# A change to a kernel

A Trainium2 kernel in raw Bass. Each change is traced through the code before it is run; then its result is given, and at the end why.

## The inputs

From the reference program:

~~~python
kernel_name = 'mk_prb_d1_jaxref_r8_4c99b2'
~~~

The reference program's inputs, by name, type and shape:

~~~text
L0_attn_x: float32 [8, 512, 128]
L0_attn_ln_w: float32 [128]
L0_attn_ln_b: float32 [128]
L0_attn_uv_w: float32 [640, 128]
L0_attn_uv_b: float32 [640]
L0_attn_gamma: float32 [2, 128]
L0_attn_beta: float32 [2, 128]
L0_attn_w: float32 [127]
L0_attn_o_w: float32 [128, 256]
L0_attn_o_b: float32 [128]
L0_ffn_W_router: float32 [128, 8]
L0_ffn_W_up: float32 [8, 128, 512]
L0_ffn_W_down: float32 [8, 512, 128]
L0_ffn_W_sh_up: float32 [128, 512]
L0_ffn_W_sh_down: float32 [512, 128]
~~~

## The kernel

This version passes the check below. Parts that the changes do not touch are left out, as marked.

~~~python
from contextlib import ExitStack
import numpy as np
import concourse.bass as bass
from concourse import mybir
from concourse.bass import ds
F32 = mybir.dt.float32
F32R = mybir.dt.float32r
I32 = mybir.dt.int32
ALU = mybir.AluOpType
ACT = mybir.ActivationFunctionType
AX = mybir.AxisListType
P = 128
B, T, D = 8, 512, 128
NT = B * T // P
TB = T // P
EU = 256
S = 128
HALF = S // 2
NE, H, TOPK = 8, 512, 2
HC = H // P
WREL = 127
EPS = 1e-5
# ... lines 23 to 29 stand in the diff
SPARE = 1 + TOPK * NT * P
RESULT_ROWS = SPARE + SLOT_TILES * P + NT * P
BIAS_W = T + (TB - 1) * P
# ... lines 33 to 39 stand in the diff
    c = np.zeros((P, C_W), np.float32)
# ... lines 41 to 47 stand in the diff
    c[:, C_COS:C_COS + T] = np.concatenate([np.cos(angle), np.cos(angle)])
    c[:, C_SIN:C_SIN + T] = np.concatenate([-np.sin(angle), np.sin(angle)])
    return c
def build(nc, x, ln_w, ln_b, uv_w, uv_b, gamma, beta, w, o_w, o_b,
          w_router, w_up, w_down, w_sh_up, w_sh_down, consts, out):
    x_v = x.rearrange("b (t p) d -> p (b t) d", p=P)
    out_v = out.rearrange("b (t p) d -> p (b t) d", p=P)
    slots_in = nc.dram_tensor("slots_in", (SLOT_TILES * P, ROW_W), F32).ap()
    results = nc.dram_tensor("results", (RESULT_ROWS, D), F32).ap()
    by_distance = nc.dram_tensor("by_distance", (P, 2 * T), F32).ap()
    slots_in_v = slots_in.rearrange("(s p) d -> p s d", p=P)
    results_v = results[1:SPARE].rearrange("(k n p) d -> p k n d", k=TOPK, p=P)
    with ExitStack() as ctx:
        def sb(name, shape, dt=F32):
            return ctx.enter_context(nc.sbuf_tensor(name, shape, dt))
# ... lines 63 to 67 left out
        ow = sb("ow", [P, 2 * D])
        shup_hi, shup_lo = sb("shup_hi", [P, H], F32R), sb("shup_lo", [P, H], F32R)
        shdn = sb("shdn", [P, HC, D])
        w_hi, w_lo = sb("w_hi", [P, 2, H], F32R), sb("w_lo", [P, 2, H], F32R)
        region = sb("region", [P, (B - 2) * TOPK * T])
        w_raw = region[:, 0:4 * H].rearrange("p (b h) -> p b h", b=4)
        wdn = sb("wdn", [P, NE, HC, D])
        x_all = sb("x_all", [P, NT, D])
        xs2 = sb("xs2", [P, TB, D])
        x2_hi, x2_lo = sb("x2_hi", [P, T], F32R), sb("x2_lo", [P, T], F32R)
        x1_hi, x1_lo = sb("x1_hi", [P, T], F32R), sb("x1_lo", [P, T], F32R)
        v = sb("v", [P, TB, EU])
        qk_hi, qk_lo = sb("qk_hi", [P, 2, T], F32R), sb("qk_lo", [P, 2, T], F32R)
        g = sb("g", [P, 2, T])
        kern = sb("kern", [P, TB, T])
# ... lines 83 to 85 left out
        cst = sb("cst", [P, C_COS])
        ident, below = cst[:, C_ID:C_ID + P], cst[:, C_LT:C_LT + P]
        ones = sb("ones", [P, P])
        zeros = sb("zeros", [P, ROW_W])
        w_sb = sb("w_sb", [P, WREL])
        N_ROWS = NT * ROW_W
        work = sb("work", [P, N_ROWS + 7680])
        def cut(at, shape):
            n = int(np.prod(shape))
            v = work[:, at:at + n]
            names = "abcd"[:len(shape)]
            return v.rearrange(f"p ({' '.join(names)}) -> p {' '.join(names)}", **dict(zip(names, shape)))
        xs1 = cut(0, (NT, ROW_W))
        silu_b, ut, vf = [cut(N_ROWS + k * 1024, (2, T)) for k in range(3)]
        vf = cut(N_ROWS + 2048, (TB, EU))
        rot1, rot2, sh = [cut(N_ROWS + k * 1024, (2, T)) for k in range(3, 6)]
        out_t = cut(N_ROWS + 6144, (T,))
        stage = cut(N_ROWS + 6656, (2, H))
        early = wdn[:, :, :, :].rearrange("p e c d -> p (e c d)")
        def early_cut(at, shape):
            n = int(np.prod(shape))
            names = "abcd"[:len(shape)]
# ... lines 108 to 116 stand in the diff
        lnb_row, uv_lnb = early_cut(1216, (P,)), early_cut(2176, (4, P))
        spare_g = g[:, :, :].rearrange("p t d -> p (t d)")
        uvt_v, lnb_bc = spare_g[:, 0:EU], spare_g[:, EU:EU + P]
        hid_t = cut(9344, (2, HC, PAIR * P))
        slot_y = cut(11392, (4, D))
        sx_hi, sx_lo = sb("sx_hi", [P, 2, PAIR * P], F32R), sb("sx_lo", [P, 2, PAIR * P], F32R)
        homes = [region[:, b * TOPK * T:(b + 1) * TOPK * T] for b in range(B - 2)]
        homes += [part[:, :, :].rearrange("p b h -> p (b h)").bitcast(F32) for part in (w_hi, w_lo)]
        picked = [home.rearrange("p (k t d) -> p k t d", k=TOPK, t=TB) for home in homes]
        slot_x = sb("slot_x", [P, 2, 2, ROW_W])
        row_sum, spare_row = sb("row_sum", [P, 8, 2]), sb("spare_row", [P, 2])
        dest = sb("dest", [P, 8], I32)
        mean_s, mean_d, var_s = sb("mean_s", [P, NT]), sb("mean_d", [P, NT]), sb("var_s", [P, NT])
        neg_mean, minus_half = sb("neg_mean", [P, NT]), sb("minus_half", [P, NT])
        shift, var_eps = sb("shift", [P, NT]), sb("var_eps", [P, NT])
        inv, per_var = sb("inv", [P, 2, NT]), sb("per_var", [P, NT])
# ... lines 133 to 136 left out
        gam, gam_sw = sb("gam", [P, 2]), sb("gam_sw", [P, 2])
        bet, bet_sw = sb("bet", [P, 2]), sb("bet_sw", [P, 2])
        wr = sb("wr", [P, NE])
        probs = sb("probs", [P, NT, NE])
        denom = sb("denom", [P, NT])
        weight = sb("weight", [P, TOPK, NT])
# ... lines 143 to 152 stand in the diff
              ("ident", "cst", "lnw", "lnb", "lnb_c", "cols", "turn_cols", "wr", "ob", "wide", "cos_sin", "uv", "ow", "x0", "x1", "x2", "x3", "w", "dist", "bias")}
        ld_shup = sem("ld_shup")
        ld_w = [sem(f"ld_w{i}") for i in range(4)]
        ld_wdn = sem("ld_wdn")
        zero_filled = sem("zero_filled")
        IN_FLIGHT = TOPK
# ... lines 159 to 166 left out
        stat_chain, route_chain = sem("stat_chain"), sem("route_chain")
# ... lines 168 to 170 left out
        slots_made, routed = sem("slots_made"), sem("routed")
# ... lines 172 to 183 left out
        ld_slots = [sem("ld_slots0"), sem("ld_slots1")]
        row_summed, dest_parts, dest_made, returning = sem("row_summed"), sem("dest_parts"), sem("dest_made"), sem("returning")
        returned = [sem(f"returned{i}") for i in range(4)]
        sx_turned, sx_hi_made, sx_lo_made, w_hi_made, w_lo_made = (
            sem("sx_turned"), sem("sx_hi_made"), sem("sx_lo_made"), sem("w_hi_made"), sem("w_lo_made"))
        up_done, relu_done, hid_a_made, hid_b_made, dn_done, y_made = (
            sem("up_done"), sem("relu_done"), sem("hid_a_made"), sem("hid_b_made"), sem("dn_done"), sem("y_made"))
# ... lines 191 to 195 left out
        RING = [("x1", 0), ("x2", 0), ("base", 0), ("bsw", 0), ("rt", 0)]
# ... lines 197 to 207 left out
        AT = {slot: n for n, slot in enumerate(RING)}
        def ring(name, b):
            return banks[AT[name, b] % 4]
        def ready(name, b):
            return AT[name, b] + 1
        P_AV, P_OUT, P_ROUTE = banks[4:6], banks[6], banks[7]
        P_SX, P_UP, P_Y = (banks[0], banks[7]), (banks[1:3], banks[3:5]), banks[5:7]
# ... lines 215 to 221 stand in the diff
            def back(self, lag):
                return Tile(self.looped, self.const - lag)
# ... lines 224 to 229 stand in the diff
                return not isinstance(self.looped, int) or 0 <= self.const < TILES
        def sequence_turns(eng, turn):
            for b in range(LAST):
                turn(b, b == 0, False, b)
        def expert_steps(eng, step, load=None):
            def several(turn, first, last=STEPS):
                at = Tile(turn, first)
                ids = load(at) if load else [None] * UNROLL
                for j in range(min(UNROLL, last - first)):
                    step(at.back(-j), j, ids[j])
            several(0, 0)
            with eng.Fori(0, IN_LOOP) as i:
                several(i * UNROLL, UNROLL)
            for first in range((IN_LOOP + 1) * UNROLL, STEPS, UNROLL):
                several(0, first)
        def fetch(eng, b, k):
            eng.dma_start(picked[b][:, k], results_v[:, k, b * TB:(b + 1) * TB, :]).then_inc(fetched[b], 16)
        @block.sync
        def _(sp):
            def load_rows(c, a, z):
                sp.dma_start(x_all[:, a:z, :], x_v[:, a:z, :]).then_inc(ld[f"x{c}"], 16)
            def cols(dst, src):
                sp.dma_start(dst, src, allow_slow_non_contiguous=True).then_inc(ld["cols"], 16)
            sp.dma_start(w_sb[:, :], w.rearrange("(a n) -> a n", a=1).broadcast_to([P, WREL])).then_inc(ld["w"], 16)
            load_rows(0, 0, FIRST)
            for dst, dst_sw, src in ((gam, gam_sw, gamma), (bet, bet_sw, beta)):
                for to, of in ((dst[:, :], src), (dst_sw[0:HALF, :], src[:, HALF:S]), (dst_sw[HALF:S, :], src[:, 0:HALF])):
                    sp.dma_start(to, of.rearrange("a s -> s a"), allow_slow_non_contiguous=True).then_inc(ld["turn_cols"], 16)
# ... lines 258 to 262 left out
            sp.dma_start(cos_sin[:, :, :], consts[:, C_COS:C_W].rearrange("p (a t) -> p a t", a=2)).then_inc(ld["cos_sin"], 16)
            sp.dma_start(vb_bc[:, :], uv_b[EU:2 * EU].rearrange("(a e) -> a e", a=1).broadcast_to([P, EU])).then_inc(ld["wide"], 16)
            load_rows(2, 12, 20)
            sp.wait_ge(ld["dist"], 16)
            shifted = bass.AP(by_distance.tensor, by_distance.offset + P - 1, [[2 * T - 1, P], [1, BIAS_W]])
            sp.dma_start(bias_t[:, :], shifted).then_inc(ld["bias"], 16)
            sp.dma_start(wr[:, :], w_router, allow_slow_non_contiguous=True).then_inc(ld["wr"], 16)
            load_rows(3, 20, NT)
            sp.dma_start(ob_c[:, :], o_b.rearrange("(p a) -> p a", a=1), allow_slow_non_contiguous=True).then_inc(ld["ob"], 16)
            sp.dma_start(shdn[:, :, :], w_sh_down.rearrange("(c p) d -> p c d", p=P)).then_inc(ld_shdn, 16)
            sp.wait_ge(zeros_set, 1)
            sp.dma_start(slots_in_v, zeros[:, :].unsqueeze(1).broadcast_to([P, SLOT_TILES, ROW_W])).then_inc(zero_filled, 16)
            sp.wait_ge(routed, 1)
            for e in range(0, NE, 2):
                sp.dma_start(wdn[:, e:e + 2], w_down[e:e + 2].rearrange("e (c p) d -> p e c d", p=P)).then_inc(ld_wdn, 16)
            ids = [sp.alloc_register(f"up_expert{k}") for k in range(UNROLL)]
            def owners(first, n):
                sp.load(ids[:n], owner[0:1, ds(first, n)])
                return [sp.snap(r, min_val=0, max_val=NE - 1) for r in ids[:n]]
# ... lines 282 to 288 stand in the diff
                sp.wait_ge(tokens_sent[lane], 16 * TOPK * NT // IN_FLIGHT)
            for j in range(2):
                load_slots(j, slice(PAIR * j, PAIR * j + PAIR))
            with sp.Fori(0, IN_LOOP) as i:
                experts = owners(i * UNROLL + UNROLL, UNROLL)
                for j in range(UNROLL):
                    sp.wait_ge(sx_turned, i * UNROLL + (j + 1))
                    sp.wait_ge(dest_made, i * (PAIR * UNROLL) + PAIR * (j + 1))
                    load_slots(j, ds(i * (PAIR * UNROLL) + PAIR * (j + 2), PAIR))
# ... lines 298 to 313 stand in the diff
            for b in range(B):
                sp.wait_ge(sum_made, b + 1)
                if b == LAST:
                    sp.wait_ge(mixed, START + B)
                sp.dma_start(out_v[:, b * TB:(b + 1) * TB, :], x_all[:, b * TB:(b + 1) * TB, :]).then_inc(stored, 16)
            sp.wait_ge(stored, B * 16)
        @block.scalar
        def _(act):
# ... lines 322 to 332 left out
            act.dma_start(lnb_row, ln_b.rearrange("(a h) -> a h", a=1).broadcast_to([P, D])).then_inc(ld["lnb"], 16)
            act.dma_start(lnb_c[:, :], ln_b.rearrange(as_col, a=1), allow_slow_non_contiguous=True).then_inc(ld["lnb_c"], 16)
            act.dma_start(ow_raw, o_w.rearrange("p (c e) -> p c e", c=2)).then_inc(ld["ow"], 16)
            act.dma_start(cst[:, C_LT:C_COS], consts[:, C_LT:C_COS]).then_inc(ld["cst"], 16)
# ... lines 337 to 343 left out
            def value_weights():
                act.wait_ge(uvw_made, 2)
                act.copy(uvt_v, banks[4][:, EU:2 * EU])
                act.wait_ge(ld["lnb_c"], 16)
                act.copy(lnb_bc, lnb_c[:, :].broadcast_to([P, P])).then_inc(lnb_made, 1)
            def output_weights():
                act.wait_ge(ow_turned, 1)
                act.copy(ow[:, :], banks[5][:, 0:2 * D]).then_inc(ow_made, 1)
            def norm(g):
                act.wait_ge(shift_made, {1: 1, 2: 2, 3: 2, 4: 2}.get(g, 3))
                for t in range(g * TB, g * TB + TB):
                    last = act.activation(xs1[:, t, X0:X0 + D], x_all[:, t, :], ACT.Identity, bias=shift[:, t:t + 1], scale=inv1[:, t:t + 1])
                last.then_inc(xs1_act, 1)
            def shared_weights_hi():
                act.wait_ge(ld_shup, 16)
                act.copy(shup_hi[:, :], stage[:, 0, :]).then_inc(shup_hi_made, 1)
            def routing_copied(g):
# ... lines 361 to 363 left out
                act.copy(route_xt[g % 2].rearrange("p t d -> p (t d)"), ring("rt", g)[:, :]).then_inc(rx_copied, 1)
# ... lines 365 to 371 left out
            def second_rows_hi(b):
                act.copy(x2_hi[:, :], of_ring("x2", b)).then_inc(x2_hi_made, 1)
            def first_rows_hi(b):
                act.copy(x1_hi[:, :], of_ring("x1", b)).then_inc(x1_hi_made, 1)
# ... lines 376 to 386 left out
            def v_silu(b):
                for n in range(2):
                    act.wait_ge(v_biased, START + b * 2 + (n + 1))
                    act.wait_ge(av_done, START + b * TB)
# ... lines 391 to 397 left out
            def shared_relu(b, c):
                product = of_ring(f"sh{c}", b)
                act.wait_ge(shdn_done, START + b * HC + (c - 1) if c >= 2 else START + b * HC)
                act.activation(sh[:, c % 2, :], product, ACT.Relu).then_inc(sh_relu, 1)
# ... lines 402 to 465 left out
            act.wait_ge(ld["ob"], 16)
            sequence_turns(act, turn)
            output_out(LAST - 1)
            act.wait_ge(mixed, START + LAST)
            def step(s, j, _):
                if s.exists():
# ... lines 472 to 490 stand in the diff
            output_out(LAST)
        @block.vector
        def _(dve):
            for s in (qk_made, qk_lo_made, mixed, g_made, kern_biased, x2_lo_made, x1_lo_made, v_biased, rot2_made):
                dve.sem_inc(s, START)
            count = {}
            def link(chain, ins):
                count[chain.name] = count.get(chain.name, 0) + 1
                ins.then_inc(chain, 1)
                dve.wait_ge(chain, count[chain.name])
# ... lines 501 to 503 left out
            dve.memset(ends[:, :, :], 0.0)
# ... lines 505 to 509 left out
            def variances(tiles):
                dve.wait_ge(stat_chain, count[stat_chain.name])
                mean, apart, var = mean_s[:, tiles], mean_d[:, tiles], var_s[:, tiles]
                dve.tensor_tensor(mean, st[:, tiles, 1], st[:, tiles, 4], ALU.add)
                dve.tensor_tensor(apart, st[:, tiles, 1], st[:, tiles, 4], ALU.subtract)
                link(stat_chain, dve.tensor_tensor(var, st[:, tiles, 2], st[:, tiles, 5], ALU.add))
                dve.tensor_scalar(neg_mean[:, tiles], mean, -0.5, None, ALU.mult)
                dve.tensor_scalar(var, var, 1.0 / D, None, ALU.mult)
                link(stat_chain, dve.tensor_tensor(apart, apart, apart, ALU.mult))
                link(stat_chain, dve.scalar_tensor_tensor(var, apart, 0.25, var, ALU.mult, ALU.add))
                link(var_made, dve.tensor_scalar(var_eps[:, tiles], var, EPS, None, ALU.add))
                link(stat_chain, dve.reciprocal(per_var[:, tiles], var_eps[:, tiles]))
                link(stat_chain, dve.tensor_tensor(inv2[:, tiles], var, per_var[:, tiles], ALU.mult))
                count[var_made.name] += 1
                dve.tensor_scalar(inv2[:, tiles], inv2[:, tiles], EPS, None, ALU.add).then_inc(var_made, 1)
            statistics(0, 0, FIRST)
            variances(slice(0, FIRST))
            def first_norm(b):
                dve.wait_ge(inv_made, 1)
                for t in range(b * TB, b * TB + TB):
                    last = dve.tensor_scalar(xs1[:, t, X0:X0 + D], x_all[:, t, :], neg_mean[:, t:t + 1], inv1[:, t:t + 1],
                                             ALU.add, ALU.mult)
                last.then_inc(xs1_made, 1)
            def second_norm(b, first=False):
# ... lines 534 to 539 left out
                for t in range(TB):
                    n = b * TB + t
                    last = dve.tensor_scalar(xs2[:, t, :], xs1[:, n, X0:X0 + D], inv2[:, n:n + 1], None, ALU.mult)
                last.then_inc(xs2_made, 1)
            def second_rows_lo(b):
                dve.wait_ge(x2_hi_made, b + 1)
                dve.tensor_tensor(x2_lo[:, :], ring("x2", b)[:, :], x2_hi[:, :].bitcast(F32), ALU.subtract).then_inc(x2_lo_made, 1)
            def first_rows_lo(b):
                dve.wait_ge(x1_hi_made, b + 1)
                dve.tensor_tensor(x1_lo[:, :], ring("x1", b)[:, :], x1_hi[:, :].bitcast(F32), ALU.subtract).then_inc(x1_lo_made, 1)
            flat = "p t e -> p (t e)"
            every = [P, NT, NE]
            order = cst[:, C_ORDER:C_ORDER + NE].unsqueeze(1).broadcast_to(every)
            def select(k, which, p):
                link(route_chain, dve.tensor_reduce(weight[:, k, :], p, AX.X, ALU.max))
                link(route_chain, dve.tensor_tensor(prod, p, weight[:, k, :].unsqueeze(2).broadcast_to(every), ALU.is_equal))
                link(route_chain, dve.tensor_tensor(prod, prod, order, ALU.mult))
                link(route_chain, dve.tensor_reduce(best[:, k, :], prod, AX.X, ALU.max))
                link(route_chain, dve.tensor_tensor(which, prod, best[:, k, :].unsqueeze(2).broadcast_to(every), ALU.is_equal))
# ... lines 559 to 562 left out
            def routing_second():
                link(route_chain, dve.scalar_tensor_tensor(others.rearrange(flat), first.rearrange(flat), -2.0,
                                                           probs[:, :, :].rearrange(flat), ALU.mult, ALU.add))
                select(1, second, others)
                dve.tensor_tensor(chosen.rearrange(flat), first.rearrange(flat), second.rearrange(flat), ALU.add)\
                   .then_inc(chosen_made, 1)
            def routing_weights():
                dve.memset(sums, 0.0)
                link(route_chain, dve.tensor_tensor(denom[:, :], weight[:, 0, :], weight[:, 1, :], ALU.add))
                link(route_chain, dve.tensor_scalar(denom[:, :], denom[:, :], 1e-6, None, ALU.add))
                link(route_chain, dve.reciprocal(denom[:, :], denom[:, :]))
                for k, at in enumerate((0, SENT_W)):
                    dve.tensor_scalar(xs1[:, :, at], cst[:, C_ROW:C_ROW + NT], float(1 - SPARE + k * NT * P), None, ALU.add)
                    dve.tensor_tensor(xs1[:, :, at + 1], weight[:, k, :], denom[:, :], ALU.mult)
            def routing_counts():
                dve.wait_ge(counted, 1)
                dve.tensor_copy(place.rearrange(flat), P_ROUTE[:, 0:NT * NE])
                link(route_chain, dve.tensor_copy(sums[:, 0, 16:, :].rearrange(flat), P_ROUTE[:, NT * NE:2 * NT * NE]))
                for n in range(5):
                    src, dst, by = sums[:, n % 2], sums[:, (n + 1) % 2], 1 << n
                    link(route_chain, dve.tensor_tensor(dst[:, 16:16 + NT, :], src[:, 16:16 + NT, :],
# ... lines 584 to 613 stand in the diff
                dve.tensor_tensor(rot1, base_qk[:, 0], cos_sin[:, 0:1, :].broadcast_to([P, 2, T]), ALU.mult)\
                   .then_inc(rot1_made, 1)
                dve.wait_ge(base_made, START + b * 4 + 4)
                dve.tensor_tensor(rot2, base_qk[:, 1], cos_sin[:, 1:2, :].broadcast_to([P, 2, T]), ALU.mult)\
                   .then_inc(rot2_made, 1)
            def rotate_sum(b):
                dve.wait_ge(rot1_made, b + 1)
                dve.wait_ge(rot2_made, START + b + 1)
                dve.tensor_tensor(rot1, rot1, rot2, ALU.add).then_inc(qk_made, 1)
            def qk_split(b):
                dve.wait_ge(qk_hi_made, b + 1)
                dve.wait_ge(qk_made, START + b + 1)
                dve.tensor_tensor(qk_lo[:, :, :], rot1, qk_hi[:, :, :].bitcast(F32), ALU.subtract).then_inc(qk_lo_made, 1)
            def v_bias(b):
                dve.wait_ge(v_made, START + b * 2)
                for n in range(2):
                    dve.wait_ge(ring_ready, ready(f"v{n}", b))
                    dve.tensor_tensor(vf[:, 2 * n:2 * n + 2, :], ring(f"v{n}", b)[:, :].rearrange("p (t e) -> p t e", t=2),
                                      vb_bc[:, :].unsqueeze(1).broadcast_to([P, 2, EU]), ALU.add).then_inc(v_biased, 1)
            def kernel_square(b, j):
                dve.wait_ge(ring_ready, ready(f"qk{j}", b))
                if j == 0:
                    dve.wait_ge(av_done, START + b * TB)
                at = (TB - 1 - j) * P
                dve.scalar_tensor_tensor(kern[:, j, :], ring(f"qk{j}", b)[:, :], float(S) ** -0.5,
                                         bias_t[:, at:at + T], ALU.mult, ALU.add).then_inc(kern_biased, 1)
                dve.wait_ge(kern_biased, START + b * TB + (j + 1))
                dve.scalar_tensor_tensor(kern[:, j, :], kern[:, j, :], 0.0, kern[:, j, :],
                                         ALU.max, ALU.mult).then_inc(kern_made, 1)
            def gate(b):
                dve.wait_ge(out_acc, START + b)
                for n in range(2):
                    dve.wait_ge(av_done, START + b * TB + TB)
                    dve.wait_ge(ut_made, START + b * 2 + (n + 1))
                    dve.tensor_tensor(g[:, n, :], P_AV[n][:, :], ut[:, n, :], ALU.mult).then_inc(g_made, 1)
            def mix(b):
                rows = x_all[:, b * TB:(b + 1) * TB, :]
                if b == LAST:
                    dve.wait_ge(sum_made, B)
                dve.tensor_tensor(rows, rows, xs1[:, b * TB:(b + 1) * TB, X0:X0 + D], ALU.add).then_inc(rows_added, 1)
                dve.wait_ge(ring_ready, ready("fin", b))
                dve.wait_ge(rows_added, b + 1)
                dve.tensor_tensor(rows, ring("fin", b)[:, :].rearrange("p (t d) -> p t d", t=TB), rows, ALU.add).then_inc(mixed, 1)
            def shared_weights_lo():
                dve.wait_ge(shup_hi_made, 1)
                dve.tensor_tensor(shup_lo[:, :], stage[:, 0, :], shup_hi[:, :].bitcast(F32), ALU.subtract).then_inc(shup_lo_made, 1)
            def combine(b):
                rows = x_all[:, b * TB:(b + 1) * TB, :]
                dve.wait_ge(fetched[b], TOPK * 16)
                dve.tensor_tensor(rows, rows, picked[b][:, 0], ALU.add).then_inc(half_sum, 1)
                dve.wait_ge(half_sum, b + 1)
                dve.tensor_tensor(rows, rows, picked[b][:, 1], ALU.add).then_inc(sum_made, 1)
# ... lines 666 to 712 left out
            dve.scalar_tensor_tensor(uvw_lo[:, 512:UVC], banks[5][:, 0:UVC - 512], lnw_c[:, :], uvw_hi[:, 512:UVC].bitcast(F32),
                                     ALU.mult, ALU.subtract).then_inc(uvw_made, 1)
            second_rows_lo(0)
            dve.wait_ge(uv_copied, 2)
            dve.scalar_tensor_tensor(uvw_lo[:, 0:512], banks[4][:, :], lnw_c[:, :], uvw_hi[:, 0:512].bitcast(F32),
                                     ALU.mult, ALU.subtract).then_inc(uvw_made, 1)
            dve.wait_ge(ld["uv"], 3 * 16)
            dve.wait_ge(ld["lnb"], 16)
            by_lnb = lnb_row.unsqueeze(1).broadcast_to([P, 2, P])
            dve.tensor_tensor(uv_lnb[:, 0:2, :], uv_raw[:, 0:2, :], by_lnb, ALU.mult).then_inc(uvb_parts, 1)
            dve.tensor_tensor(uv_lnb[:, 2:4, :], uv_raw[:, 4:6, :], by_lnb, ALU.mult).then_inc(uvb_parts, 1)
            dve.wait_ge(uvb_parts, 2)
            dve.tensor_reduce(uvbias[:, :], uv_lnb, AX.X, ALU.add).then_inc(uvb_parts, 1)
            dve.wait_ge(ld["cols"], 4 * 16)
            dve.wait_ge(uvb_parts, 3)
            dve.tensor_tensor(uvbias[:, :], uvbias[:, :], uvb_c[:, :], ALU.add).then_inc(uvb_made, 1)
# ... lines 729 to 733 left out
            dve.tensor_tensor(vb_bc[:, :], banks[6][:, 0:EU], vb_bc[:, :], ALU.add).then_inc(vb_made, 1)
            dve.wait_ge(ld["cos_sin"], 16)
            rotate_base(0)
            rotate_sum(0)
            dve.wait_ge(vb_made, 1)
            dve.wait_ge(ld["cst"], 16)
            sequence_turns(dve, turn)
            gate(LAST - 1)
            mix(LAST - 1)
# ... lines 743 to 749 stand in the diff
                                      ALU.subtract).then_inc(w_lo_made, 1)
# ... lines 751 to 780 stand in the diff
            turn(LAST, False, True, LAST)
            for b in (0, 1, 2):
                combine(b)
            gate(LAST)
            for b in (3, 4, 5, 6, LAST):
                combine(b)
            mix(LAST)
        @block.gpsimd
        def _(pool):
            def root(to, of, tiles):
                pool.tensor_tensor(to[:, tiles], of[:, tiles], minus_half[:, tiles], ALU.pow).then_inc(inv_made, 1)
            def mean_shift(tiles, done):
                pool.wait_ge(inv_made, done)
                pool.tensor_tensor(shift[:, tiles], neg_mean[:, tiles], inv1[:, tiles], ALU.mult).then_inc(shift_made, 1)
# ... lines 795 to 799 left out
            pool.tensor_copy(dist_row[:, 0:top], w_sb[:, WREL - 1:WREL].broadcast_to([P, top]))
# ... lines 801 to 803 left out
            pool.tensor_copy(dist_row[:, low:2 * T], w_sb[:, 0:1].broadcast_to([P, 2 * T - low])).then_inc(dist_made, 1)
            pool.wait_ge(pads_set, 1)
            pool.wait_ge(var_made, 1)
            root(inv1, var_eps, slice(0, FIRST))
            pool.wait_ge(var_made, 2)
            root(inv2, inv2, slice(0, FIRST))
            pool.wait_ge(var_made, 3)
            root(inv1, var_eps, slice(FIRST, 8))
            mean_shift(slice(FIRST, 8), 3)
            pool.wait_ge(var_made, 4)
            root(inv2, inv2, slice(FIRST, 8))
            root(inv1, var_eps, slice(8, 20))
            mean_shift(slice(8, 20), 5)
            pool.wait_ge(var_made, 5)
            root(inv1, var_eps, slice(20, NT))
            mean_shift(slice(20, NT), 6)
            root(inv2, inv2, slice(8, 20))
            pool.wait_ge(var_made, 6)
            root(inv2, inv2, slice(20, NT))
# ... lines 823 to 825 left out
            for t in range(NT):
                for k in range(TOPK):
                    at = slice(k * 2, k * 2 + SENT_W)
                    lane, turns = (t * TOPK + k) % IN_FLIGHT, (t * TOPK + k) // IN_FLIGHT
                    if turns > 0:
                        pool.wait_ge(tokens_sent[lane], 16 * turns)
                    pool.indirect_dma_start(slots_in, bass.IndirectOffsetOnAxis(slot_i[:, k, t:t + 1], 0),
                                            xs1[:, t, at], None, element_offset=k * 2).then_inc(tokens_sent[lane], 16)
# ... lines 834 to 842 stand in the diff
                            pool.wait_ge(up_done, s.back(LAG_UP).plus(2, by=2))
                        pool.sem_inc(returning, 1)
                        pool.indirect_dma_start(results, bass.IndirectOffsetOnAxis(dest[:, at:at + 1], 0),
                                                slot_y[:, k, :], None).then_inc(returned[k], 16)
            expert_steps(pool, step)
        @block.tensor
        def _(pe):
            for s in (shdn_done, av_done, out_acc):
                pe.sem_inc(s, START)
            def product(dst, w_hi, w_lo, m_hi, m_lo, start=True, stop=True):
                pe.matmul(dst, w_hi, m_lo, start=start, stop=False)
                pe.matmul(dst, w_lo, m_hi, start=False, stop=False)
                return pe.matmul(dst, w_hi, m_hi, start=False, stop=stop)
# ... lines 856 to 871 left out
            def routing_logits(g):
                pe.wait_ge(rx_copied, g + 1)
                for t in range(TB):
                    n = (g * TB + t) * NE
                    last = pe.matmul(P_ROUTE[:, n:n + NE], route_xt[g % 2][:, t, :], wr[:, :], start=True, stop=True)
                last.then_inc(logits_made, 1)
            def routing_counted():
                pe.wait_ge(chosen_made, 1)
                picks = chosen.rearrange("p t e -> p (t e)")
                pe.matmul(P_ROUTE[:, 0:NT * NE], below, picks, start=True, stop=True)
                pe.matmul(P_ROUTE[:, NT * NE:2 * NT * NE], ones[:, :], picks, start=True, stop=True).then_inc(counted, 1)
# ... lines 883 to 886 left out
            def ring_free(name, b):
                if AT[name, b] >= 4:
                    by, of = RING[AT[name, b] - 4]
                    if by == "rt":
                        pe.wait_ge(rx_copied, of + 1)
                    else:
                        read, per, nth = READ[by]
                        pe.wait_ge(read, START + of * per + nth)
            def turned(name, b, made, row):
                sem, n = made
# ... lines 897 to 924 left out
            def values(b, j):
                pe.wait_ge(kern_made, b * TB + (j + 1))
# ... lines 927 to 1044 left out
            pe.wait_ge(ld_wdn, 16 * (NE // 2))
            id_regs = [pe.alloc_register(f"expert{k}") for k in range(UNROLL)]
            def load(s):
                first = s.back(LAG_DN)
                there = [k for k in range(UNROLL) if first.back(-k).exists()]
                regs = [id_regs[k] for k in there]
                pe.load(regs, owner[0:1, ds(first.back(-there[0]).plus(0), len(regs))])
                ids = dict(zip(there, [pe.snap(r, min_val=0, max_val=NE - 1) for r in regs]))
                return [ids.get(k) for k in range(UNROLL)]
            def step(s, j, dn_e):
                if s.exists():
# ... lines 1056 to 1062 stand in the diff
                if n.exists():
                    pe.wait_ge(sx_lo_made, n.plus(1))
# ... lines 1065 to 1074 stand in the diff
                if n.exists():
# ... lines 1076 to 1084 stand in the diff
                        last.then_inc(dn_done, 1)
            expert_steps(pe, step, load)
            pe.wait_ge(y_made, SLOT_TILES)
            turn(LAST, False, True, LAST)
            output(LAST)
            output_turned(LAST)
_INS = ["L0_attn_x", "L0_attn_ln_w", "L0_attn_ln_b", "L0_attn_uv_w", "L0_attn_uv_b", "L0_attn_gamma", "L0_attn_beta",
        "L0_attn_w", "L0_attn_o_w", "L0_attn_o_b", "L0_ffn_W_router", "L0_ffn_W_up", "L0_ffn_W_down",
        "L0_ffn_W_sh_up", "L0_ffn_W_sh_down"]
def kernel(**inputs):
# ... lines 1095 to 1106 left out
    args.append(nc.dram_tensor("out_0", (B, T, D), F32, kind="ExternalOutput").ap())
# ... lines 1108 to 1110 left out
~~~

## The check

Each version is built for the chip and then run in the instruction-level simulator with its race detector on. The run must end, and the outputs must be finite and agree with the reference within bounds. A version can fail by a data race, a semaphore race, a deadlock, NaN or inf, wrong values, a read of memory that it has not written, or a refusal by the build. The simulator fills memory that was never written with NaN and refuses most reads of bytes that still belong to an earlier tile. The race detector takes semaphore waits and drains, with what follows from them, as order. Queue order serves between TensorE's matmuls and transposes, except in the row-tile case below; on another engine it does not order a compute instruction's write after an earlier compute instruction's read, whatever the distance. It also counts as data races, when nothing orders them, two engines on one PSUM bank and 32-partition quadrant, reads included; two matmuls from different row tiles of one tiling mode into one bank and quadrant; and two Pool instructions in which different Q7 cores both read or both write the same 16 partitions, the cores being counted from each operand's start partition. A wait on an engine's compute instruction covers its earlier compute instructions. Most reads of SBUF or PSUM bytes last written under another tensor's name are refused, padding included.

## Change 1, to the kernel above

~~~diff
--- before.py
+++ after.py
@@ -23,7 +23,8 @@
 START = 1
 PAIR = 2
 TILES = (TOPK * NT * P + NE * (PAIR * P - 1)) // (PAIR * P)
-SLOT_TILES = PAIR * TILES
+FULL = (TOPK * NT + NE - 1) // PAIR
+SLOT_TILES = PAIR * FULL + TILES - FULL
 X0, ROW_W = 2, D + 4
 SENT_W = D + 2
 FIRST = 4
@@ -33,7 +34,7 @@
 UVC = 768
 BASE, BSW = 512, 640
 C_ID, C_LT, C_ORDER, C_ROW = 0, 128, 256, 264
-C_COS = C_ROW + SLOT_TILES
+C_COS = C_ROW + PAIR * TILES
 C_SIN = C_COS + T
 C_W = C_SIN + T
 def shape_constants():
@@ -41,7 +42,7 @@
     c[:, C_ID:C_ID + P] = np.eye(P)
     c[:, C_LT:C_LT + P] = np.triu(np.ones((P, P)), 1)
     c[:, C_ORDER:C_ORDER + NE] = NE - np.arange(NE)
-    c[:, C_ROW:C_ROW + SLOT_TILES] = SPARE + np.arange(P)[:, None] + P * np.arange(SLOT_TILES)[None, :]
+    c[:, C_ROW:C_ROW + PAIR * TILES] = SPARE + np.arange(P)[:, None] + P * np.arange(PAIR * TILES)[None, :]
     part = np.arange(HALF, dtype=np.float32) / np.float32(HALF)
     inv = np.power(10000.0, part.astype(np.float64)).astype(np.float32)
     angle = (np.arange(T, dtype=np.float32)[None, :] * inv[:, None]).astype(np.float64)
@@ -108,9 +109,9 @@
             return early[:, at:at + n].rearrange(f"p ({' '.join(names)}) -> p {' '.join(names)}", **dict(zip(names, shape)))
         others, first, second, chosen, prod, place = [early_cut(k * NT * NE, (NT, NE)) for k in range(6)]
         best = early_cut(1536, (TOPK, NT))
-        after = early_cut(1600, (TILES, NE))
-        sums = early_cut(2176, (2, 16 + NT, NE))
-        route_xt = early_cut(2944, (TB, D)), early_cut(3456, (TB, D))
+        after = early_cut(1600, (TILES, 2 * NE))
+        sums = early_cut(2240, (2, 16 + NT, NE))
+        route_xt = early_cut(3072, (TB, D)), early_cut(3584, (TB, D))
         dist_row = early[:, 0:2 * T]
         st = early_cut(1024, (NT, 6))
         uv_raw, ow_raw = early_cut(2944, (6, P)), early_cut(2944 + 768, (2, P))
@@ -143,10 +144,11 @@
         slot_f = sb("slot_f", [P, TOPK, NT])
         slot_i = sb("slot_i", [P, TOPK, NT], I32)
         tiles_i = sb("tiles_i", [P, NE], I32)
-        tiles_n = sb("tiles_n", [P, NE], I32)
-        ends = sb("ends", [P, 2, 4 + NE])
-        starts = sb("starts", [P, NE])
-        owner_f = sb("owner_f", [P, TILES])
+        parts_n = sb("parts_n", [P, 2 * NE], I32)
+        tail_at = sb("tail_at", [P, NE])
+        ends = sb("ends", [P, 2, 8 + 2 * NE])
+        starts, to_tail, in_pairs = sb("starts", [P, NE]), sb("to_tail", [P, NE]), sb("in_pairs", [P, NE])
+        owner_f, owner_n = sb("owner_f", [P, TILES]), sb("owner_n", [P, TILES])
         owner = sb("owner", [P, TILES], I32)
         banks = [bank(f"bank{i}") for i in range(8)]
         ld = {n: sem(f"ld_{n}") for n in
@@ -215,7 +217,7 @@
         LAG_UP, LAG_DN, LAG_BACK = 1, 2, 3
         STEPS = TILES + LAG_BACK
         UNROLL = 4
-        IN_LOOP = TILES // UNROLL - 1
+        IN_LOOP = FULL // UNROLL - 1
         class Tile:
             def __init__(self, looped, const):
                 self.looped, self.const = looped, const
@@ -224,6 +226,12 @@
             def plus(self, k, by=1):
                 k += by * self.const
                 return k if isinstance(self.looped, int) else self.looped * by + k
+            def parts(self):
+                return PAIR if not isinstance(self.looped, int) or self.const < FULL else 1
+            def part_count(self, k):
+                if not isinstance(self.looped, int):
+                    return self.plus(k, by=PAIR)
+                return k + PAIR * min(self.const, FULL) + max(self.const - FULL, 0)
             def is_at_least(self, n):
                 return not isinstance(self.looped, int) or self.const >= n
             def exists(self):
@@ -282,7 +290,8 @@
             def load_up(j, e):
                 sp.dma_start(w_raw[:, j % 4, :], w_up[ds(e, 1)].rearrange("a p h -> p (a h)")).then_inc(ld_w[j % 4], 16)
             def load_slots(j, at):
-                sp.dma_start(slot_x[:, j % 2], slots_in_v[:, at, :]).then_inc(ld_slots[j % 2], 16)
+                n = PAIR if not isinstance(at, slice) else at.stop - at.start
+                sp.dma_start(slot_x[:, j % 2, 0:n], slots_in_v[:, at, :]).then_inc(ld_slots[j % 2], 16)
             for j, e in enumerate(owners(0, UNROLL)):
                 load_up(j, e)
             for lane in range(IN_FLIGHT):
@@ -298,16 +307,18 @@
                     sp.wait_ge(w_lo_made, i * UNROLL + (j + 1))
                     load_up(j, experts[j])
             done = IN_LOOP * UNROLL
-            experts = owners(done + UNROLL, TILES - done - UNROLL)
             for s in range(done, TILES - 2):
+                if (s - done) % UNROLL == 0 and s + UNROLL < TILES:
+                    experts = owners(s + UNROLL, min(UNROLL, TILES - s - UNROLL))
                 sp.wait_ge(sx_turned, s + 1)
-                sp.wait_ge(dest_made, PAIR * (s + 1))
-                load_slots(s, slice(PAIR * (s + 2), PAIR * (s + 3)))
+                sp.wait_ge(dest_made, Tile(0, s).part_count(Tile(0, s).parts()))
+                n = Tile(0, s + 2)
+                load_slots(s, slice(n.part_count(0), n.part_count(n.parts())))
                 if s + UNROLL < TILES:
                     sp.wait_ge(w_lo_made, s + 1)
-                    load_up(s, experts[s - done])
+                    load_up(s, experts[(s - done) % UNROLL])
             for r in range(4):
-                sp.wait_ge(returned[r], 16 * ((TILES + 1 - r // PAIR) // 2))
+                sp.wait_ge(returned[r], 16 * (((TILES if r % PAIR == 0 else FULL) + 1 - r // PAIR) // 2))
             for b in range(B):
                 fetch(sp, b, 0)
                 fetch(sp, b, 1)
@@ -472,19 +483,20 @@
                     act.wait_ge(sx_turned, s.plus(1))
                     if s.is_at_least(2):
                         act.wait_ge(up_done, s.plus(-2, by=2))
-                    act.copy(sx_hi[:, j % 2, :], P_SX[j % 2][:, 0:PAIR * P]).then_inc(sx_hi_made, 1)
+                    act.copy(sx_hi[:, j % 2, 0:s.parts() * P], P_SX[j % 2][:, 0:s.parts() * P]).then_inc(sx_hi_made, 1)
                     act.wait_ge(ld_w[j % 4], s.back(j % 4).plus(16, by=4))
                     act.copy(w_hi[:, j % 2, :], w_raw[:, j % 4, :]).then_inc(w_hi_made, 1)
                 n, h = s.back(LAG_UP), (j - LAG_UP) % 2
                 if n.exists():
                     if n.is_at_least(2):
-                        act.wait_ge(dn_done, n.plus(-2, by=2))
+                        act.wait_ge(dn_done, n.back(1).part_count(0))
+                    width = n.parts() * P
                     for m in range(2):
                         act.wait_ge(up_done, n.plus(m + 1, by=2))
-                        act.activation(hid_t[:, h, 2 * m:2 * m + 2, :].rearrange("p c s -> p (c s)"), P_UP[h][m][:, :], ACT.Relu)\
-                           .then_inc(relu_done, 1)
+                        made = P_UP[h][m][:, :].rearrange("p (c s) -> p c s", c=2)[:, :, 0:width]
+                        act.activation(hid_t[:, h, 2 * m:2 * m + 2, 0:width], made, ACT.Relu).then_inc(relu_done, 1)
                     act.wait_ge(relu_done, n.plus(1, by=2))
-                    kept = hid_t[:, h, 0:2, :].rearrange("p c s -> p (c s)")
+                    kept = hid_t[:, h, 0:2, 0:width]
                     act.activation(kept, kept, ACT.Square).then_inc(hid_a_made, 1)
             expert_steps(act, step)
             turn(LAST, False, True, LAST)
@@ -584,30 +596,45 @@
                                                         src[:, 16 - by:16 - by + NT, :], ALU.add))
             run = sums[:, 1]
             def routing_tiles():
-                link(route_chain, dve.tensor_scalar(tiles_i[:, :], run[:, 15 + NT, :], float(PAIR * P - 1), None, ALU.add))
-                link(route_chain, dve.tensor_scalar(tiles_n[:, :], tiles_i[:, :], 8, None, ALU.logical_shift_right))
-                link(route_chain, dve.tensor_copy(ends[:, 0, 4:], tiles_n[:, :]))
-                for n in range(3):
+                pairs, odd = slice(0, NE), slice(NE, 2 * NE)
+                link(route_chain, dve.tensor_scalar(tiles_i[:, :], run[:, 15 + NT, :], float(P - 1), None, ALU.add))
+                link(route_chain, dve.tensor_scalar(tiles_i[:, :], tiles_i[:, :], 7, None, ALU.logical_shift_right))
+                link(route_chain, dve.tensor_scalar(parts_n[:, pairs], tiles_i[:, :], 1, None, ALU.logical_shift_right))
+                link(route_chain, dve.scalar_tensor_tensor(parts_n[:, odd], parts_n[:, pairs], -2.0, tiles_i[:, :], ALU.mult, ALU.add))
+                link(route_chain, dve.tensor_copy(ends[:, 0, 8:], parts_n[:, :]))
+                dve.tensor_scalar(in_pairs[:, :], ends[:, 0, 8:8 + NE], float(PAIR * P), None, ALU.mult)
+                for n in range(4):
                     src, dst, by = ends[:, n % 2], ends[:, (n + 1) % 2], 1 << n
-                    link(route_chain, dve.tensor_tensor(dst[:, 4:], src[:, 4:], src[:, 4 - by:4 - by + NE], ALU.add))
-                link(route_chain, dve.tensor_scalar(starts[:, :], ends[:, 1, 3:3 + NE], float(PAIR * P), None, ALU.mult))
+                    link(route_chain, dve.tensor_tensor(dst[:, 8:], src[:, 8:], src[:, 8 - by:8 - by + 2 * NE], ALU.add))
+                until = ends[:, 0]
+                dve.tensor_scalar(starts[:, :], until[:, 7:7 + NE], float(PAIR * P), None, ALU.mult)
+                link(route_chain, dve.tensor_scalar(tail_at[:, :], until[:, 7 + NE:7 + 2 * NE], float(FULL), float(P), ALU.min, ALU.mult))
+                link(route_chain, dve.scalar_tensor_tensor(to_tail[:, :], until[:, 7 + NE:7 + 2 * NE], float(P), tail_at[:, :], ALU.mult, ALU.add))
+                link(route_chain, dve.tensor_tensor(to_tail[:, :], to_tail[:, :], in_pairs[:, :], ALU.subtract))
+                link(route_chain, dve.tensor_tensor(to_tail[:, :], to_tail[:, :], starts[:, :], ALU.subtract))
             def routing_slots():
+                def of_expert(row):
+                    return row[:, :].unsqueeze(1).broadcast_to([P, NT, NE])
                 link(route_chain, dve.tensor_tensor(place, run[:, 15:15 + NT, :], place, ALU.add))
-                link(route_chain, dve.tensor_tensor(place, place,
-                                                    starts[:, :].unsqueeze(1).broadcast_to([P, NT, NE]), ALU.add))
+                link(route_chain, dve.tensor_tensor(others, place, of_expert(in_pairs), ALU.is_ge))
+                link(route_chain, dve.tensor_tensor(others, others, of_expert(to_tail), ALU.mult))
+                link(route_chain, dve.tensor_tensor(place, place, of_expert(starts), ALU.add))
+                link(route_chain, dve.tensor_tensor(place, place, others, ALU.add))
                 for k, which in enumerate((first, second)):
                     link(route_chain, dve.tensor_tensor(prod, place, which, ALU.mult))
                     link(route_chain, dve.tensor_reduce(slot_f[:, k, :], prod, AX.X, ALU.add))
                 dve.tensor_copy(slot_i[:, :, :].rearrange("p k t -> p (k t)"), slot_f[:, :, :].rearrange("p k t -> p (k t)"))\
                    .then_inc(slots_made, 1)
             def routing_owners():
-                link(route_chain, dve.tensor_scalar(ends[:, 0, 4:], ends[:, 1, 4:], float(PAIR * P), float(SPARE), ALU.mult, ALU.add))
-                row_of_tile = cst[:, C_ROW:C_ROW + SLOT_TILES].rearrange("p (n two) -> p n two", two=PAIR)[:, :, 0:1]
+                link(route_chain, dve.tensor_scalar(ends[:, 1, 8:], ends[:, 0, 8:], float(PAIR * P), float(SPARE), ALU.mult, ALU.add))
+                row_of_tile = cst[:, C_ROW:C_ROW + PAIR * TILES].rearrange("p (n two) -> p n two", two=PAIR)[:, :, 0:1]
                 link(route_chain, dve.tensor_tensor(
-                    after, row_of_tile.broadcast_to([P, TILES, NE]),
-                    ends[:, 0, 4:].unsqueeze(1).broadcast_to([P, TILES, NE]), ALU.is_ge))
+                    after, row_of_tile.broadcast_to([P, TILES, 2 * NE]),
+                    ends[:, 1, 8:].unsqueeze(1).broadcast_to([P, TILES, 2 * NE]), ALU.is_ge))
                 link(route_chain, dve.tensor_reduce(owner_f[:, :], after, AX.X, ALU.add))
-                dve.tensor_scalar(owner[:, :], owner_f[:, :], float(NE - 1), None, ALU.min).then_inc(routed, 1)
+                link(route_chain, dve.tensor_scalar(owner_f[:, :], owner_f[:, :], float(2 * NE - 1), None, ALU.min))
+                link(route_chain, dve.tensor_scalar(owner_n[:, :], owner_f[:, :], float(NE), float(-NE), ALU.is_ge, ALU.mult))
+                dve.tensor_tensor(owner[:, :], owner_f[:, :], owner_n[:, :], ALU.add).then_inc(routed, 1)
             def rotate_base(b):
                 dve.wait_ge(base_made, START + b * 4 + 2)
                 dve.wait_ge(qk_lo_made, START + b)
@@ -743,7 +770,8 @@
             def step(s, j, _):
                 if s.exists():
                     dve.wait_ge(sx_hi_made, s.plus(1))
-                    dve.tensor_tensor(sx_lo[:, j % 2, :], P_SX[j % 2][:, 0:PAIR * P], sx_hi[:, j % 2, :].bitcast(F32),
+                    width = slice(0, s.parts() * P)
+                    dve.tensor_tensor(sx_lo[:, j % 2, width], P_SX[j % 2][:, width], sx_hi[:, j % 2, width].bitcast(F32),
                                       ALU.subtract).then_inc(sx_lo_made, 1)
                     dve.wait_ge(w_hi_made, s.plus(1))
                     dve.tensor_tensor(w_lo[:, j % 2, :], w_raw[:, j % 4, :], w_hi[:, j % 2, :].bitcast(F32),
@@ -751,30 +779,31 @@
                 n, h = s.back(LAG_UP), (j - LAG_UP) % 2
                 if n.exists():
                     dve.wait_ge(relu_done, n.plus(2, by=2))
-                    kept = hid_t[:, h, 2:4, :].rearrange("p c s -> p (c s)")
+                    kept = hid_t[:, h, 2:4, 0:n.parts() * P]
                     dve.tensor_tensor(kept, kept, kept, ALU.mult).then_inc(hid_b_made, 1)
                 n = s.back(LAG_DN)
                 if n.exists():
-                    for half in range(PAIR):
+                    for half in range(n.parts()):
                         k = (j - LAG_DN) % 2 * PAIR + half
-                        dve.wait_ge(dn_done, n.plus(half + 1, by=PAIR))
+                        dve.wait_ge(dn_done, n.part_count(half + 1))
                         if n.is_at_least(2):
                             dve.wait_ge(returned[k], n.back((j - LAG_DN) % 2).plus(0, by=8))
                         w_at = (j - LAG_DN) % UNROLL * PAIR + half
                         times = row_sum[:, w_at, 1:2]
                         dve.tensor_scalar(slot_y[:, k, :], P_Y[half][:, 0:D], times, None, ALU.mult).then_inc(y_made, 1)
                 if s.exists():
-                    pair = slice(j % UNROLL * PAIR, (j % UNROLL + 1) * PAIR)
+                    parts = s.parts()
+                    pair = slice(j % UNROLL * PAIR, j % UNROLL * PAIR + parts)
                     row_of = row_sum[:, pair, 0]
                     if s.is_at_least(1):
-                        dve.wait_ge(dest_made, s.plus(0, by=PAIR))
-                    dve.tensor_tensor(row_sum[:, pair, :], slot_x[:, j % 2, :, 0:2], slot_x[:, j % 2, :, SENT_W:ROW_W], ALU.add)\
-                       .then_inc(row_summed, PAIR)
-                    dve.wait_ge(row_summed, s.plus(PAIR, by=PAIR))
-                    dve.scalar_tensor_tensor(spare_row[:, :], row_of, 0.0, cst[:, C_ROW:C_ROW + SLOT_TILES][:, ds(s.plus(0, by=PAIR), PAIR)],
-                                             ALU.is_equal, ALU.mult).then_inc(dest_parts, PAIR)
-                    dve.wait_ge(dest_parts, s.plus(PAIR, by=PAIR))
-                    dve.tensor_tensor(dest[:, pair], row_of, spare_row[:, :], ALU.add).then_inc(dest_made, PAIR)
+                        dve.wait_ge(dest_made, s.part_count(0))
+                    dve.tensor_tensor(row_sum[:, pair, :], slot_x[:, j % 2, 0:parts, 0:2], slot_x[:, j % 2, 0:parts, SENT_W:ROW_W], ALU.add)\
+                       .then_inc(row_summed, parts)
+                    dve.wait_ge(row_summed, s.part_count(parts))
+                    dve.scalar_tensor_tensor(spare_row[:, 0:parts], row_of, 0.0, cst[:, C_ROW:C_ROW + SLOT_TILES][:, ds(s.part_count(0), parts)],
+                                             ALU.is_equal, ALU.mult).then_inc(dest_parts, parts)
+                    dve.wait_ge(dest_parts, s.part_count(parts))
+                    dve.tensor_tensor(dest[:, pair], row_of, spare_row[:, 0:parts], ALU.add).then_inc(dest_made, parts)
             expert_steps(dve, step)
             rotate_base(LAST)
             rotate_sum(LAST)
@@ -834,9 +863,9 @@
             def step(s, j, _):
                 n = s.back(LAG_BACK)
                 if n.exists():
-                    for half in range(PAIR):
+                    for half in range(n.parts()):
                         k, at = (j - LAG_BACK) % 2 * PAIR + half, (j - LAG_BACK) % UNROLL * PAIR + half
-                        pool.wait_ge(y_made, n.plus(half + 1, by=PAIR))
+                        pool.wait_ge(y_made, n.part_count(half + 1))
                         if half == 0 and s.exists():
                             pool.wait_ge(sx_turned, s.plus(1))
                         if half == 1 and s.back(LAG_UP).exists():
@@ -1056,7 +1085,7 @@
                     pe.wait_ge(ld_slots[j % 2], s.back(j % 2).plus(16, by=8))
                     if s.is_at_least(2):
                         pe.wait_ge(sx_lo_made, s.plus(-1))
-                    for t in range(PAIR):
+                    for t in range(s.parts()):
                         last = pe.transpose(P_SX[j % 2][:, t * P:(t + 1) * P], slot_x[:, j % 2, t, X0:X0 + D], ident)
                     last.then_inc(sx_turned, 1)
                 n, h = s.back(LAG_UP), (j - LAG_UP) % 2
@@ -1065,10 +1094,11 @@
                     pe.wait_ge(w_lo_made, n.plus(1))
                     if n.is_at_least(2):
                         pe.wait_ge(relu_done, n.plus(-2, by=2))
+                    width = n.parts() * P
                     for c in range(HC):
-                        of = slice(c * P, (c + 1) * P)
-                        last = product(P_UP[h][c // 2][:, c % 2 * PAIR * P:(c % 2 + 1) * PAIR * P], w_hi[:, h, of], w_lo[:, h, of],
-                                       sx_hi[:, h, :], sx_lo[:, h, :])
+                        of, to = slice(c * P, (c + 1) * P), c % 2 * PAIR * P
+                        last = product(P_UP[h][c // 2][:, to:to + width], w_hi[:, h, of], w_lo[:, h, of],
+                                       sx_hi[:, h, 0:width], sx_lo[:, h, 0:width])
                         if c % 2 == 1:
                             last.then_inc(up_done, 1)
                 n, h = s.back(LAG_DN), (j - LAG_DN) % 2
@@ -1076,9 +1106,9 @@
                     pe.wait_ge(hid_a_made, n.plus(1))
                     pe.wait_ge(hid_b_made, n.plus(1))
                     of = ds(dn_e, 1)
-                    for half in range(PAIR):
+                    for half in range(n.parts()):
                         if n.is_at_least(1):
-                            pe.wait_ge(y_made, n.plus(half + 1 - PAIR, by=PAIR))
+                            pe.wait_ge(y_made, n.back(1).part_count(half + 1))
                         for c in range(HC):
                             last = pe.matmul(P_Y[half][:, 0:D], hid_t[:, h, c, half * P:(half + 1) * P],
                                              wdn[:, of, c, :].rearrange("p a d -> p (a d)"), start=(c == 0), stop=(c == HC - 1))
~~~

### Trace

Step 1. Hunks in diff order.
- Constants: FULL, SLOT_TILES (was PAIR*TILES), C_COS and the C_ROW table.
- `early` cuts: after widens, sums and route_xt move.
- Small tensors: parts_n, tail_at, ends, to_tail, in_pairs, owner_n.
- IN_LOOP; Tile.parts and part_count.
- sync: load_slots, static owners and load_up, `returned` waits.
- scalar step: sx_hi width, dn_done wait, Relu/Square shapes.
- Routing: routing_tiles, routing_slots, routing_owners.
- vector step: sx_lo, square, slot_y, row_sum/dest counts.
- gpsimd step: halves, y_made wait.
- tensor step: transposes, up products into P_UP, P_Y matmuls.

Step 2. Constants. TILES = (8192+2040)//256 = 39, FULL = 71//2 = 35, SLOT_TILES = 70+4 = 74. C_COS = 264+78 = 342, unchanged. Is 35 pairs enough? Sum of ceil(n/128) over 8 experts is at most (8192+8*127)//128 = 71, so pairs are at most 35. Pairs plus odd parts = (parts+odds)/2, at most 39. Every pair therefore lands below tile 35, where two parts exist.

Step 3. `early` layout, 4096 floats. after: 1600 + 39*16 = 2224, below 2240. sums: 2240 + 768 = 3008, below 3072. route_xt: 3072..3584 and 3584..4096, which ends exactly at the edge. New overlaps: sums with uv_raw chunk 0 (2944..3072), after with uv_lnb (2176..), and route_xt[0] with uv_raw chunk 4.

Could ScalarE's rt copy for g=0 hit chunk 4 before VectorE's second `uv_lnb[:, 2:4, :]` multiply reads it? The old route_xt[0] already covered chunk 1, which the first multiply reads, so an order after that one existed. The printed increments after the first multiply are its own and the second's on `uvb_parts`, then the reduce and `uvb_made`. Unless a wait for exactly one `uvb_parts` serves, the same order covers the second multiply. ScalarE's own waits there are left out. PE's transposes of chunk 4 precede its rt transposes in PE order. sums and after are written in routing, after VectorE has consumed the uv results and waited for `uvb_parts` 3. The call order of the routing functions is left out.

Step 4. routing_tiles. (n+127)>>7 gives parts; >>1 gives pairs; pairs*-2 + parts gives 0 or 1. These are small integers, exact in fp32. ends is [2, 24], its first 8 columns zeroed by `dve.memset(ends[:, :, :], 0.0)`. The four scan steps shift by 1, 2, 4, 8 over 16 entries, reading from column 0 at by=8. The halves go 0→1→0→1→0, so the result is in ends[:, 0], and `until = ends[:, 0]` agrees.

The unlinked in_pairs reads ends[:, 0], which scan step n=1 overwrites. Step n=0 is later and linked, and its wait covers in_pairs. starts is unlinked as well; tail_at's link covers it before to_tail subtracts it.

Step 5. Row arithmetic. Tile t starts at 128*(t+min(t,35)). tail_at = min(until,35)*128, then until*128 is added. For odd entry e, `until[:, 7+NE+e]` is the exclusive prefix, and column 15 holds all pairs for e=0. A rank at or above in_pairs becomes rank + starts + (tail row - in_pairs - starts) = tail row + remainder, with remainder below 128. An expert with even parts never has such a rank. `others` was last read in linked select operations. Every new read in this chain follows a link.

Step 6. Owners. `ends[:, 1, 8:]` = until*256+SPARE is compared with SPARE+p+256t. With p<256 this is t>=until. The count over 16 is capped at 15, and 8 is subtracted where it is at least 8. For the first tail, with all 8 pair ends passed and odd[0]=1, the count is 8 and the owner 0. Unused tiles get owner 7, inside the snap bounds. ends[:, 1] was last read by linked scan step n=3.

Step 7. Loop bounds. IN_LOOP = 35//4-1 = 7. The prologue does steps 0..3, the loop 4..31, the static tail 32..41. In-loop tiles are at most 31, so parts()=2 and part_count is the old expression.

sync loop: slots are loaded up to tile 24+3+2 = 29 and experts up to 31. Static s=28..36: owners(32,4) at s=28 and owners(36,3) at s=32. load_up runs while s<=34, so indices are 0..3 and then 0..2. Slots: s=32 gives tile 34, slice 68:70; s=33 gives tile 35, slice 70:71; s=36 gives tile 38, slice 73:74. Destination widths match. The dest_made waits equal the parts through tile s: 70 at s=34, 71 at s=35.

Step 8. `returned` totals. r=0: 40//2 = 20 even tiles of 0..38. r=2: 19. r=1: 36//2 = 18 even tiles of 0..34. r=3: 17. All can be reached, and PE's y_made wait of 74 equals 35*2+4. `returning` now gets 74 increments; no wait on it is printed.

Step 9. Down path. PE before P_Y[0] of tile 35 waits y_made >= part_count(tile 34)+1 = 69, the half-0 read of tile 34. For tile 36 it is 71, the read of tile 35. P_Y[1] is unused after tile 34. ScalarE waits dn_done >= part_count(n-1, 0): for n=36 that is 70, tiles through 34, so hid_t of tile 34 is free. For n=37 it is 71. No wait exceeds what is produced.

Step 10. Is dest protected when tails wait only for half 0? At s=37 VectorE writes dest column 2 alone. The step's y for tile 35 waits on returned[2] >= 8*(35-1) = 272, that is 17 returns, tile 33's included. Tile 33's half 1 sits in column 3, which is not rewritten. At s=35 and s=36 the y tiles are 33 and 34, with both halves waited. At s=38 column 4 is rewritten, and returned[0] >= 288 covers tile 34's half 0. row_sum follows the same columns, its old reads being covered through y_made and the return.

Step 11. Part counts on VectorE. row_summed, dest_parts and dest_made rise by parts, and each wait on row_summed and dest_parts is part_count(parts). At s=38 that is 73+1 = 74. `ds(73, 1)` fits the 74-wide cst slice. Spare rows SPARE+128*index+p are unique and within RESULT_ROWS. GpSimd's y_made waits use the same order.

Step 12. Operand regions in tails. Products write P_UP columns 0:128 and 256:384. Relu views the bank as [2,256] and reads 0:128 of each, all written. hid_t 0:128 is written and half 0 reads exactly that. sx_hi, sx_lo and P_SX widths agree. Start flags on successive groups in one bank follow finished groups, so clearing the has_written bits loses nothing.

Step 13. PE ids. Static first=32, 36, 40 load tiles 30..33, 34..37 and 38. All lie within owner's 39 columns. SBUF growth is about 380 bytes per partition; the total cannot be formed because allocations are left out.

Step 14. Weighing. No fault was found in counts, rows, shapes or order. The riskiest new access is route_xt[0] over uv_raw chunk 4, closed by the `uvb_parts`/`uvb_made` sequence after both multiplies, with ScalarE's waits unseen. Next is the tail rewrite of dest, closed by `dve.wait_ge(returned[k], ...)` together with the one-column slice. The forecast is that the check passes.

Verdict before the run: it passes the check (chance of passing: 87 in 100).

### Result

The version passed the check. It also gave the right result on a Trainium2 chip.

## Why change 1 passed

A near version deadlocked:

~~~text
DeadlockException: Deadlock detected!
simulate(): machine quiescent with 6 timeline(s) still parked — deadlock:
  Core 0: ACT waits for PE, PE waits for ACT.
  The program has branches, so an instruction said to be still to come may never run.
  Core 0: ACT is stuck at I-1021 (EventSemaphore, just before kernel.py:497): dn_done (Sem206) is 73 and must be >= 74. PE I-4357 (Matmult, kernel.py:1113) would add 1, but comes 8 instructions after I-4329, where PE is stuck.
[cut]
~~~

From that version to this one:

~~~diff
--- before.py
+++ after.py
@@ -490,5 +490,5 @@
                 if n.exists():
                     if n.is_at_least(2):
-                        act.wait_ge(dn_done, n.plus(-2, by=2))
+                        act.wait_ge(dn_done, n.back(1).part_count(0))
                     width = n.parts() * P
                     for m in range(2):
~~~

The count of finished down products could most easily have broken. `dn_done` rises once per part, and tiles 35 to 38 have one part each, so the old closed form no longer names the right tile. ScalarE must not rewrite `hid_t[:, h]` for tile n before PE has finished tile n-2. `act.wait_ge(dn_done, n.back(1).part_count(0))` says this: it counts all parts before tile n-1, which is 70 for n=36, 71 for n=37 and 72 for n=38.

The near version kept `n.plus(-2, by=2)`, that is 2n-2. The two forms agree up to n=36. At n=37 it asks 72, tile 36 included: one tile too strict, yet reachable. At n=38 it asks 74, the total, which includes tile 38's own down product. The message reports `dn_done` at 73, all parts through tile 37 (70+3), and says that PE's Matmult I-4357 would add the last one. PE is parked 8 instructions before it, likely at `pe.wait_ge(hid_a_made, n.plus(1))` for tile 38, which only the ScalarE code behind the blocked wait can meet.

The deciding rule comes from the code: a wait in part units must count only work that does not depend on the waiter's code behind that wait. The message confirms it.

The trace in hindsight. Step 9 decided it. It gave 70 for n=36 and 71 for n=37, and closed with "No wait exceeds what is produced". It did not write out n=38, the tile where the near version stops; there the wait is 72 against 73 already made.
Steps 2, 3, 7, 8, 10, 11 and 13 recount correctly, including the 74 parts, the 39 tiles and the 380 bytes of growth.
Step 3 rested on left-out ScalarE waits for `route_xt[0]` over `uv_raw`, and on the unseen call order of the routing functions. Step 13 could not form the space total. The pass settles these for the build and the simulator's check; the chip run shows a right result.

To carry over. When the last tiles of a pipeline signal fewer times than the rest, recompute every wait on that semaphore for the very last tile, and check that its target leaves out increments that depend on the waiting engine's code behind that wait.
